# A change to a kernel

A Trainium2 kernel in raw Bass for eight cores. Each change is traced through the code before it is run; then its result is given, and at the end why.

## The inputs

From the reference program:

~~~python
kernel_name = 'mk_decoder_preln_d1_seqx_r4_006ba0'
~~~

The reference program's inputs, by name, type and shape, before any split over the cores:

~~~text
x: float32 [32, 128, 512]
ctx_512: float32 [32, 128, 128]
L0_attn_W_in: float32 [512, 1536]
L0_attn_b_in: float32 [1536]
L0_attn_W_out: float32 [512, 512]
L0_attn_b_out: float32 [512]
L0_attn_gamma: float32 [512]
L0_attn_beta: float32 [512]
L0_ffn_W_r: float32 [8, 512]
L0_ffn_b_r: float32 [8]
L0_ffn_W1: float32 [2048, 512]
L0_ffn_b1: float32 [2048]
L0_ffn_W2: float32 [512, 2048]
L0_ffn_b2: float32 [512]
L0_ffn_A1: float32 [8, 8, 512]
L0_ffn_B1: float32 [8, 2048, 8]
L0_ffn_A2: float32 [8, 8, 2048]
L0_ffn_B2: float32 [8, 512, 8]
~~~

## The kernel

This version passes the check below. Parts that the changes do not touch are left out, as marked.

~~~python
from contextlib import ExitStack
import numpy as np
import concourse.bass as bass
from concourse import mybir
F32 = mybir.dt.float32
F16 = mybir.dt.float16
ALU = mybir.AluOpType
ACT = mybir.ActivationFunctionType
AX = mybir.AxisListType
NCORES = 8
P = 128
BATCH, S, D = 32, 128, 512
ROWS = BATCH // NCORES
GB = 2
NG = ROWS // GB
T = GB * S
KC = D // P
F = 2048
FC = F // P
NH, KVH, DH = 32, 8, 16
HPG = NH // KVH
PAIRS = NH // 2
SLOT = 64
# ... lines 24 to 28 left out
SCORE_SCALE = DH ** -0.5
# ... lines 30 to 36 left out
SM = 2.0 ** 6
SH = 2.0 ** 4
RING = 4
# ... lines 40 to 42 left out
    def __init__(self, sem, per_group, by=1):
        self.sem, self.per_group, self.by = sem, per_group, by
    def count(self, g, k=None):
        k = self.per_group if k is None else k
        return g * (self.per_group * self.by) + k * self.by
class Chain:
    def __init__(self, eng, sig):
        self.eng, self.sig, self.g, self.n = eng, sig, 0, 0
# ... lines 51 to 55 left out
    def link(self, instruction):
        self.step(instruction)
        self.eng.wait_ge(self.sig.sem, self.sig.count(self.g, self.n))
    def end(self):
        assert self.n == self.sig.per_group, (self.sig.sem, self.n)
def build(nc, x_d, keys_d, ctx_d, kconst_d, w_in_d, cols_d, b_kv_d, w_out_d, b_out_d,
          a1r_d, b_r_d, w1t_d, w2t_d, b2_d, b1t_d, a2t_d, b2t_d, rope_d, kd_d, out_d):
    ctx = ExitStack()
    with ctx:
        def sb(name, shape, dt=F32):
            return ctx.enter_context(nc.sbuf_tensor(name, shape, dt))
        def sem(name):
            return ctx.enter_context(nc.semaphore(name))
        def sig(name, per_group, by=1):
            return Signal(sem(name), per_group, by)
        region_a = sb("w_in_and_w_out_then_w2", [P, 2 * FC * D], F16)
# ... lines 72 to 75 left out
        w1 = sb("w1", [P, 2, KC, F], F16)
        a1r = sb("a1r", [P, KC, 2, U1W], F16)
        a2 = sb("a2", [P, FC, 2, ER], F16)
        lb1h = sb("lb1h", [P, F], F16)
        lb1l = sb("lb1l", [ER, F], F16)
        lb2h = sb("lb2h", [P, D], F16)
        lb2l = sb("lb2l", [ER, D], F16)
# ... lines 83 to 91 left out
        idf = sb("idf", [P, P])
        idb = sb("idb", [P, P], F16)
# ... lines 94 to 97 left out
        ones16 = sb("ones16", [P, 1], F16)
# ... lines 99 to 109 left out
        junk = [t[:, 1, 0:D // 2].bitcast(F16) for t in xn1]
        def halves(flat):
            return flat.bitcast(F16).rearrange("p (a k t) -> p a k t", a=2, k=KC)
        xnT0 = sb("xnT0_then_h3T", [P, 2 * KC * T], F16)
# ... lines 114 to 119 left out
        EX = sb("EX", [P, 2, HPG * P])
        prs = [t.bitcast(F16).rearrange("p (b h n) -> p b h n", b=GB, h=2)
# ... lines 122 to 129 left out
        qas0 = sb("qas0", [P, 2, KC, T], F16)
# ... lines 131 to 134 left out
        t2s = ffn_scratch[:, 512:1024].bitcast(F16).rearrange("p (s a t) -> p s a t", s=2, a=2)
        HS = ffn_scratch[:, 1024:1536].rearrange("p (s t) -> p s t", s=2)
        def pairs(flat):
            return flat.bitcast(F16).rearrange("p (q t) -> p q t", t=P)
        QxT = [[pairs(KV0[:, 0, :, :].rearrange("p h n -> p (h n)")), pairs(t)]
               for t in (ffn_scratch[:, 0:1024], part_b(6))]
        ex = [EX[:, 0, :], EX[:, 1, :], *(Q2[:, i, :] for i in range(2))]
        exh, exl = ([t[:, i * HPG * P:(i + 1) * HPG * P] for t in ts for i in range(2)]
                    for ts in ((qas0[:, 0].rearrange("p k t -> p (k t)"), KV0[:, 1, 0, :].bitcast(F16)),
                               (qas0[:, 1].rearrange("p k t -> p (k t)"), ffn_scratch[:, 1024:1536].bitcast(F16))))
        keys = part_b(6)[:, 0:ROWS * S].rearrange("p (r t) -> p r t", r=ROWS)
        khl = part_b(6)[:, ROWS * S:].bitcast(F16).rearrange("p (a r t) -> p a r t", a=2, r=ROWS)
        kx = sb("kx", [P, GB, KVH, 2, P], F16)
        vst = sb("vst", [P, GB, P])
# ... lines 149 to 155 stand in the diff
        rt = sb("rt", [P, GB, U1W])
        lg = sb("lg", [P, GB, NE])
        top = sb("top", [P, 5, GB])
        sel = sb("sel", [P, 8, GB, NE])
        sume = sb("sume", [P, GB])
        rho = sb("rho", [P, GB])
        w1st = sb("w1st", [P, GB])
        rho1 = sb("rho1", [P, GB])
# ... lines 164 to 166 left out
        zz = routing[:, 2 * GB * ER:4 * GB * ER].bitcast(F16).rearrange("p (b k h e) -> p b k h e", b=GB, k=2, h=2)
        drho = routing[:, 4 * GB * ER:4 * GB * ER + GB * P].rearrange("p (b n) -> p b n", b=GB)
        zT = sb("zT", [P, 2, T], F16)
        rhoB = sb("rhoB", [P, T])
        hs = sb("hs", [P, 2, FC, T], F16)
        u2, us, z2f, z2g = (T2[:, i // 2, (i % 2) * GB * ER:(i % 2 + 1) * GB * ER].rearrange("p (b e) -> p b e", b=GB)
                            for i in range(4))
        z2s = sin[:, 0:GB * ER].bitcast(F16).rearrange("p (b h e) -> p b h e", b=GB, h=2)
        z2T = cos[:, 0:GB * P // 2].bitcast(F16).rearrange("p (b t) -> p b t", b=GB)
# ... lines 176 to 182 left out
        banks = [ctx.enter_context(nc.psum_tensor(f"bank{i}", [P, 512], F32)) for i in range(8)]
        FB, UB, AB = banks[0:2], banks[2], banks[3:8]
        YL = AB[0:2]
        HB = [[FB[0], AB[3], AB[4], FB[1]] + [(third, FB[0], FB[1])[(c - 4) % 3] for c in range(4, FC)] for third in (AB[0], AB[2])]
        UBv = UB[:, :].rearrange("p (b h e) -> p b h e", b=4, h=2)
        TURN_B = [[FB[0], FB[1]], [FB[0], FB[1]]]
        KV_B = [[[AB[3], AB[4]], [UB, AB[0]]], [[FB[0], FB[1]], [UB, AB[0]]]]
        Q_B = [[AB[1], AB[2]], [FB[0], FB[1]]]
        A_B = [AB[3], UB]
        Y_B = [[AB[4], AB[3]], [FB[0], FB[1]]]
# ... lines 193 to 234 left out
        qa_hi = sig("qa_high", GB)
        qa_lo = sig("qa_low", GB)
        y_ps = sig("y_in_psum", GB)
        x1_rdy = sig("x1_ready", GB)
        stats2 = sig("stats2_ready", GB)
        norm2 = sig("norm2_ready", GB)
        q2_rdy = sig("q_normed", GB)
        qx_hi = sig("qx_high", GB)
# ... lines 243 to 254 stand in the diff
        ex_hi_v = sig("exp_high_by_vector", KVH * GB // 2)
        ex_lo_v = sig("exp_low_by_vector", KVH * GB // 2)
        ex_lo_p = sig("exp_low_by_pool", KVH * GB // 2)
        pv_done = sig("pv_done", KVH * GB)
        on_rdy = sig("attention_normed", 2 * GB)
        x2_rdy = sig("x2_ready", 2 * GB)
        stats3 = sig("stats3_ready", GB)
        norm3 = sig("norm3_ready", GB)
# ... lines 263 to 268 left out
        rho_rdy = sig("rho_ready", 2 * GB)
        zz_rdy = sig("z_parts_ready", 1)
        zT_ps = sig("zT_in_psum", 1)
        zT_rdy = sig("zT_ready", 1)
        drho_rdy = sig("rho_diagonal_ready", GB)
        rho_ps = sig("rho_rows_in_psum", 1)
        rhoB_rdy = sig("rho_rows_ready", 1)
        dve_s1 = sig("vector_step_stats1", GB)
# ... lines 277 to 283 stand in the diff
        pool_x = sig("pool_step_x", 2 * GB)
        f1_ps = sig("hidden1_in_psum", FC)
        h1_rdy = sig("hidden1_ready", FC)
        f2_ps = sig("hidden2_in_psum", FC)
        h2_rdy = sig("hidden2_ready", FC)
        t2_rdy = sig("weighted2_ready", FC)
        t2_hi = sig("weighted2_high", FC)
        t2_lo = sig("weighted2_low", FC)
# ... lines 292 to 322 left out
        W_OUT = 2 * KC
        BEFORE_W2 = n_pieces - KC
        POOL_PIECES = [W_OUT + 4, W_OUT + 5]
        slot_of = [0, 1, 2, 3, 5, 6, 7, 8, 4, 9, 10, 11, 4, 13, 12, 13, 12, 14, 15, 4, 14]
        def staged(i, rows=P):
            shape = pieces[i][1]
            place, first, _ = stages[slot_of[i]]
            v = places[place][0:rows, first:first + int(np.prod(shape))]
# ... lines 331 to 345 left out
        def _(sp):
            def load_piece(i):
                if i >= BEFORE_W2:
                    sp.wait_ge(x1_rdy.sem, x1_rdy.count(NG - 1))
                if split_before(i):
                    wait_split(sp, split_before(i))
                for (r0, r1), src in pieces[i][0]:
                    sp.dma_start(staged(i)[r0:r1], src).then_inc(s_stage[slot_of[i]], 16)
            def spread_keys(g):
                for a in range(2):
                    for i, part in enumerate((0, 0, 1)):
# ... lines 357 to 362 stand in the diff
                load_piece(i)
                if i == 1:
                    sp.dma_start(X[:, 1, :, :], x_d[GB:2 * GB].rearrange("b s d -> s b d")).then_inc(x_in[1], 16)
            sp.dma_start(bkv[:, :], b_kv_d.partition_broadcast(P)).then_inc(s_bkv, 16)
            for i in range(KC, W_OUT):
                load_piece(i)
            sp.dma_start(rope[:, :, :], rope_d).then_inc(s_rope, 16)
            load_piece(W_OUT)
            sp.dma_start(keys[:, :, :], keys_d.rearrange("b n t -> n b t")).then_inc(s_kc, 16)
            sp.dma_start(bout[:, :], b_out_d.partition_broadcast(P)).then_inc(s_rows, 16)
            sp.dma_start(b2b[:, :], b2_d.partition_broadcast(P)).then_inc(s_rows, 16)
            sp.dma_start(brb[:, :], b_r_d.partition_broadcast(P)).then_inc(s_rows, 16)
            for i in range(W_OUT + 1, W_OUT + 6):
                load_piece(i)
            sp.wait_ge(s_khi, 1)
            sp.wait_ge(s_klo, 1)
            sp.dma_start(kd_d.rearrange("a b n t -> n a b t"), khl[:, :, :, :]).then_inc(s_kd, 16)
            sp.dma_start(vst[:, :, :], ctx_d[0:GB].rearrange("b t n -> t b n")).then_inc(v_in.sem, 16)
            sp.wait_ge(s_pconst, N_PCONST)
            for a in range(2):
                at = a * SLOT + 3 * DH
# ... lines 384 to 397 stand in the diff
                    sp.dma_start(out_d[g * GB + b], OUT[:, b, :]).then_inc(out_st.sem, 16)
            sp.wait_ge(out_st.sem, out_st.count(NG - 1))
        @block.gpsimd
        def _(pool):
            for i, v in enumerate((EPS, -0.5, -1.0, SA)):
                pool.memset(small[:, i, :], v).then_inc(s_pconst, 1)
            pool.memset(idf[:, :], 0.0).then_inc(s_pconst, 1)
            pool.memset(idb[:, :], 0.0).then_inc(s_pconst, 1)
            pool.wait_ge(s_pconst, N_PCONST - 4)
            for m in (idf, idb):
# ... lines 408 to 410 left out
            n1, l1, xc, turned = Chain(pool, pool_n1), Chain(pool, pool_l1), Chain(pool, pool_x), Chain(pool, pool_rot)
            def rsqrt(chain, dst, src, scratch):
                n = src.shape[-1]
                chain.link(pool.tensor_tensor(scratch, src, small[:, 0, 0:n], ALU.add))
                return pool.tensor_tensor(dst, scratch, small[:, 1, 0:n], ALU.pow)
            def low_weights(i, part=0, parts=1):
                low = pieces[i][3]
                rows, n = low.shape[0], pieces[i][1][0] // parts
                cs = slice(part * n, (part + 1) * n)
                pool.wait_ge(s_hi, i + 1)
                made = pool.tensor_tensor(low[:, cs], staged(i, rows)[:, cs], pieces[i][2][0:rows, cs], ALU.subtract)
                if part == parts - 1:
                    made.then_inc(s_lo_p, 1)
            def norm_scales(g):
# ... lines 425 to 428 left out
                n1.link(pool.tensor_tensor(n[:, 7, :], var, small[:, 0, :], ALU.add))
                n1.link(pool.tensor_tensor(n[:, 2, :], n[:, 7, :], small[:, 0, :], ALU.mult))
                n1.link(pool.tensor_tensor(n[:, 3, :], n[:, 2, :], var, ALU.add))
                pool.tensor_tensor(n[:, 4, :], n[:, 3, :], small[:, 1, :], ALU.pow).then_inc(norm1.sem, 1)
                n1.link(pool.tensor_tensor(n[:, 0, :], n[:, 7, :], small[:, 1, :], ALU.pow))
                n1.link(pool.tensor_tensor(n[:, 1, :], n[:, 0, :], mean, ALU.mult))
# ... lines 435 to 440 left out
            def rotate_parts(g, b):
# ... lines 442 to 445 left out
                turned.link(pool.tensor_tensor(by_cos, kv, cos.unsqueeze(1).to_broadcast([P, 2, ROT]), ALU.mult))
                for o in range(2):
                    turned.link(pool.tensor_tensor(by_sin[:, :, o::2], KV[g][:, b, :, 1 - o:ROT:2],
# ... lines 449 to 457 left out
            def token_weights(g, b):
                w = wn[:, g, b:b + 1]
                pool.wait_ge(norms.sem, norms.count(g, 2 * (b + 1)))
                l1.link(pool.tensor_tensor(w, ss[:, g, b, 0:1], ss[:, g, b, 1:2], ALU.mult))
                l1.link(pool.tensor_tensor(w, w, small[:, 1, 0:1], ALU.pow))
                pool.tensor_tensor(w, w, small[:, 3, 0:1], ALU.mult).then_inc(wn_rdy.sem, 1)
            def query_norm(g, b):
                pool.wait_ge(stats2.sem, stats2.count(g, b + 1))
                rsqrt(xc, nrm[:, g, 8, b:b + 1], mv[:, g, 1, b, 1:2], nrm[:, g, 7, b:b + 1]).then_inc(norm2.sem, 1)
            def low_exp(g, b, u):
# ... lines 468 to 472 left out
                pool.tensor_tensor(exl[i], ex[i], exh[i], ALU.subtract).then_inc(ex_lo_p.sem, 1)
            def ffn_norm(g, b):
                pool.wait_ge(stats3.sem, stats3.count(g, b + 1))
                rsqrt(xc, nrm[:, g, 9, b:b + 1], mv[:, g, 2, b, 1:2], nrm[:, g, 10, b:b + 1]).then_inc(norm3.sem, 1)
            def low_weighted(g, c):
# ... lines 478 to 481 left out
                pool.tensor_tensor(t2s[:, s, 1, :], T2[:, s, :], t2s[:, s, 0, :], ALU.subtract).then_inc(t2_lo.sem, 1)
# ... lines 483 to 485 left out
            pool.memset(Qx[0], 0.0).then_inc(s_pconst, 1)
# ... lines 487 to 497 left out
            xc.begin(0)
            l1.begin(1)
            query_norm(0, 0)
            low_weights(W_OUT + 4, 0, 4)
            query_norm(0, 1)
            for part in (1, 2):
                low_weights(W_OUT + 4, part, 4)
# ... lines 505 to 507 left out
            low_weights(W_OUT + 4, 3, 4)
            low_weights(W_OUT + 5)
            wait_split(pool, W_OUT + 5)
# ... lines 511 to 521 left out
            xc.end()
            xc.begin(1)
# ... lines 524 to 532 left out
            xc.end()
# ... lines 534 to 536 left out
        def _(act):
# ... lines 538 to 582 left out
            def high_values(g, b):
                act.wait_ge(v_in.sem, v_in.count(g))
                if g:
                    act.wait_ge(pv_done.sem, pv_done.count(g - 1, KVH * (b + 1)))
                act.activation(vx[:, b, :, 0:DH], vst[:, b, :].rearrange("p (g e) -> p g e", g=KVH), ACT.Copy, scale=SQ).then_inc(v_hi.sem, 1)
            def high_query(g, b):
                act.wait_ge(q2_rdy.sem, q2_rdy.count(g, b + 1))
                if g:
                    act.wait_ge(qxT_ps.sem, qxT_ps.count(0))
# ... lines 592 to 599 stand in the diff
                n = KVH * b + u
                act.wait_ge(st_ps.sem, st_ps.count(g, n + 1))
                if n >= RING:
                    low = ex_lo_v if n % 2 else ex_lo_p
                    act.wait_ge(low.sem, low.count(g, (n - RING) // 2 + 1))
                act.activation(ex[n % RING], AB[1 + u % 2][:, :], ACT.Exp, scale=SCORE_SCALE / (SQ * SQ), bias=lnsa[:, :]).then_inc(ex_rdy.sem, 1)
            def high_exp(g, b, u):
                n = KVH * b + u
                act.wait_ge(ex_rdy.sem, ex_rdy.count(g, n + 1))
# ... lines 609 to 611 left out
            def high_h3(g, b):
                act.wait_ge(h3T_ps.sem, h3T_ps.count(g, b + 1))
                act.activation(h3T[:, 0, :, b * S:(b + 1) * S], AB[b][:, :].rearrange("p (k t) -> p k t", k=KC), ACT.Copy, scale=SX).then_inc(h3_hi.sem, 1)
# ... lines 615 to 640 left out
            for i in range(KC, W_OUT):
                high_weights(i)
            scale_xn(1, 0)
            wait_split(act, W_OUT)
# ... lines 645 to 649 left out
            high_weights(W_OUT)
            kv_norms(0, 1)
            high_keys()
            make_base(0)
            scale_q(0, 0)
            high_product(0, 1)
            for i in range(W_OUT + 1, W_OUT + 4):
                high_weights(i)
            scale_q(0, 1)
            scale_weights(W_OUT + 4)
            act.wait_ge(s_pconst, N_PCONST)
# ... lines 661 to 681 stand in the diff
                if n % 2:
                    high_exp(0, *divmod(n - 1, KVH))
                if n == 0:
                    high_product(1, 1)
                if n == 1:
                    scale_q(1, 0)
                if n == 5:
                    high_weights(W_OUT + 8)
# ... lines 690 to 693 left out
            router_exps(0)
            high_weights(BEFORE_W2)
            for c in range(FC + 2):
                if c < FC:
                    gelu(0, c, H1, f1_ps, h1_rdy, hs_rdy)
                if c < GB:
                    high_query(1, c)
                if c >= 2:
# ... lines 702 to 710 stand in the diff
                    high_weights(BEFORE_W2 + 1 + W2_HIGH.index(c))
            for n in range(GB * KVH):
                exps(1, *divmod(n, KVH))
                if n % 2:
                    high_exp(1, *divmod(n - 1, KVH))
            high_h3(1, 0)
            high_h3(1, 1)
            router_exps(1)
# ... lines 719 to 728 left out
        def _(dve):
            dve.memset(ones[:, :], 1.0).then_inc(s_const, 1)
            dve.memset(vx[:, :, :, DH:DH + 1], SQ).then_inc(s_const, 1)
# ... lines 732 to 736 left out
            l1, xc, ff, turned = Chain(dve, dve_l1), Chain(dve, dve_x), Chain(dve, dve_ff), Chain(dve, dve_rot)
            def low_weights(i, part=0, parts=1):
                loads, shape, hi, lo, scale = pieces[i]
                rows, n = lo.shape[0], shape[0] // parts
                cs = slice(part * n, (part + 1) * n)
                dve.wait_ge(s_hi, i + 1)
                low = dve.scalar_tensor_tensor(lo[:, cs], staged(i, rows)[:, cs], scale, hi[0:rows, cs], ALU.mult, ALU.subtract)
                if part == parts - 1:
                    low.then_inc(s_lo, 1)
            def low_keys():
                dve.wait_ge(s_khi, 1)
                dve.scalar_tensor_tensor(khl[:, 1], keys[:, :, :], SQ, khl[:, 0], ALU.mult, ALU.subtract).then_inc(s_klo, 1)
            def stats(chain, g, norm, b, sig_):
                chain.link(dve.bn_stats(stat[:, g, b, :], X[:, g, b, :]))
# ... lines 751 to 756 left out
            def norm_x(g):
                dve.wait_ge(norm1.sem, norm1.count(g))
                for b in range(GB):
                    dve.tensor_scalar(xn1[g][:, b, :], X[:, g, b, :], mv[:, g, 0, b, 0:1], nrm[:, g, 4, b:b + 1], ALU.subtract, ALU.mult).then_inc(xn_rdy.sem, 1)
            def low_xn(g, b):
                dve.wait_ge(xn_hi.sem, xn_hi.count(g, b + 1))
                bs = slice(b * S, (b + 1) * S)
                dve.scalar_tensor_tensor(xnT[g][:, 1, :, bs], xn1[g][:, b, :].rearrange("p (k t) -> p k t", k=KC), SX, xnT[g][:, 0, :, bs], ALU.mult, ALU.subtract).then_inc(xn_lo.sem, 1)
# ... lines 765 to 784 left out
            def low_product(g, b):
                dve.wait_ge(pr_hi.sem, pr_hi.count(g, b + 1))
                dve.scalar_tensor_tensor(prs[g][:, b, 1, :], KV[g][:, b, 0, :], wn[:, g, b:b + 1], prs[g][:, b, 0, :], ALU.mult, ALU.subtract).then_inc(pr_lo.sem, 1)
            def make_a(g, b):
                dve.wait_ge(a_ps.sem, a_ps.count(g, b + 1))
                l1.link(dve.tensor_scalar(asum[:, g, b, :], A_B[g][:, b * KC:(b + 1) * KC],
                                          (1.0 - IDENTITY_WEIGHT) / SA, IDENTITY_WEIGHT, ALU.mult, ALU.add))
                l1.link(dve.tensor_scalar(acol[:, g, b, :], asum[:, g, b, :], SQ / (SX * SW), None, ALU.mult))
                dve.scalar_tensor_tensor(bqa[:, g, b, :], asum[:, g, b, :], SQ, bq, ALU.mult, ALU.mult).then_inc(a_rdy.sem, 1)
            def split_qa(g, b):
# ... lines 795 to 798 left out
                dve.tensor_tensor(qas[g][:, 1, :, bs], QA[g][:, b], qas[g][:, 0, :, bs], ALU.subtract).then_inc(qa_lo.sem, 1)
# ... lines 800 to 806 left out
            def make_query(g, b):
                dve.wait_ge(norm2.sem, norm2.count(g, b + 1))
                dve.tensor_scalar(Q2[:, b, :], X[:, g, b, :], mv[:, g, 1, b, 0:1], nrm[:, g, 8, b:b + 1], ALU.subtract, ALU.mult).then_inc(q2_rdy.sem, 1)
            def low_values(g, b):
                dve.wait_ge(v_hi.sem, v_hi.count(g, b + 1))
                dve.scalar_tensor_tensor(vx[:, b, :, DH + 1:], vst[:, b, :].rearrange("p (g e) -> p g e", g=KVH), SQ,
                                         vx[:, b, :, 0:DH], ALU.mult, ALU.subtract).then_inc(v_lo.sem, 1)
            def low_query(g, b):
# ... lines 815 to 836 stand in the diff
                if n >= RING:
                    dve.wait_ge(pv_done.sem, pv_done.count(g, n - RING + 1))
                i = n % RING
                dve.tensor_copy(exh[i], ex[i]).then_inc(ex_hi_v.sem, 1)
                dve.wait_ge(ex_hi_v.sem, ex_hi_v.count(g, n // 2 + 1))
                dve.tensor_tensor(exl[i], ex[i], exh[i], ALU.subtract).then_inc(ex_lo_v.sem, 1)
            def divide_values(g, b, h):
                dve.wait_ge(pv_done.sem, pv_done.count(g, KVH * b + HPG * (h + 1)))
                acc = AB[3 + h][:, 0:NH // 2 * (DH + 1)].rearrange("p (h e) -> p h e", e=DH + 1)
                xc.link(dve.reciprocal(rl[:, h, :].unsqueeze(2), acc[:, :, DH:DH + 1]))
                dve.tensor_tensor(ON[:, h, :].rearrange("p (h e) -> p h e", e=DH), acc[:, :, 0:DH],
                                  rl[:, h, :].unsqueeze(2).to_broadcast([P, NH // 2, DH]), ALU.mult).then_inc(on_rdy.sem, 1)
# ... lines 849 to 852 left out
            def stats_x2(g, b):
                dve.wait_ge(x2_rdy.sem, x2_rdy.count(g, 2 * (b + 1)))
                stats(xc, g, 2, b, stats3)
            def make_h3(g, b):
                dve.wait_ge(norm3.sem, norm3.count(g, b + 1))
                dve.tensor_scalar(XN[:, b, :], X[:, g, b, :], mv[:, g, 2, b, 0:1], nrm[:, g, 9, b:b + 1], ALU.subtract, ALU.mult).then_inc(h3_rdy.sem, 1)
            def low_h3(g, b):
                dve.wait_ge(h3_hi.sem, h3_hi.count(g, b + 1))
                bs = slice(b * S, (b + 1) * S)
                dve.scalar_tensor_tensor(h3T[:, 1, :, bs], AB[b][:, :].rearrange("p (k t) -> p k t", k=KC), SX, h3T[:, 0, :, bs], ALU.mult, ALU.subtract).then_inc(h3_lo.sem, 1)
            def spread(v):
                return v.unsqueeze(2).to_broadcast([P, GB, NE])
            def first_of(logits, top_, mask):
                xc.link(dve.tensor_tensor(sel[:, 0], logits, spread(top_), ALU.is_equal))
                xc.link(dve.tensor_tensor(sel[:, 1], sel[:, 0], descend[:, :].unsqueeze(1).to_broadcast([P, GB, NE]), ALU.mult))
                xc.link(dve.tensor_reduce(top[:, 3, :].unsqueeze(2), sel[:, 1], AX.X, ALU.max))
                xc.link(dve.tensor_tensor(mask, sel[:, 1], spread(top[:, 3, :]), ALU.is_equal))
            def read_router(g, b):
                dve.wait_ge(u1_ps.sem, u1_ps.count(g, b + 1))
                xc.link(dve.tensor_reduce(rt[:, b, :].unsqueeze(2), AB[0][:, b * 2 * U1W:(b + 1) * 2 * U1W].rearrange("p (h w) -> p w h", h=2), AX.X, ALU.add))
            def rank(g):
                xc.link(dve.scalar_tensor_tensor(lg[:, :, :], rt[:, :, ER:U1W], 1.0 / (SX * SW), brb[:, :].unsqueeze(1).to_broadcast([P, GB, NE]), ALU.mult, ALU.add))
                xc.step(dve.tensor_reduce(top[:, 1, :].unsqueeze(2), lg[:, :, :], AX.X, ALU.max, negate=True))
                xc.link(dve.tensor_reduce(top[:, 0, :].unsqueeze(2), lg[:, :, :], AX.X, ALU.max))
                first_of(lg[:, :, :], top[:, 0, :], sel[:, 2])
                xc.link(dve.scalar_tensor_tensor(sel[:, 3], sel[:, 2], -HUGE, lg[:, :, :], ALU.mult, ALU.add))
                dve.tensor_reduce(top[:, 2, :].unsqueeze(2), sel[:, 3], AX.X, ALU.max).then_inc(top_rdy.sem, 1)
            def route(g):
# ... lines 881 to 886 left out
                xc.step(masked(0, 2))
                xc.link(dve.tensor_tensor(sel[:, 5], sel[:, 4], sel[:, 2], ALU.subtract))
                xc.link(masked(1, 5))
                xc.link(dve.tensor_scalar(zz[:, :, :, 0, :], zf[:, :, :, :], 1.0 / SW, None, ALU.mult))
                dve.scalar_tensor_tensor(zz[:, :, :, 1, :].rearrange("p b k e -> p (b k) e"), zf[:, :, :, :].rearrange("p b k e -> p (b k) e"), 1.0 / SW,
                                         zz[:, :, :, 0, :].rearrange("p b k e -> p (b k) e"), ALU.mult, ALU.subtract).then_inc(zz_rdy.sem, 1)
                dve.wait_ge(rho_rdy.sem, rho_rdy.count(g))
                for b in range(GB):
                    dve.tensor_scalar(drho[:, b, :], idf[:, :], rho[:, b:b + 1], None, ALU.mult).then_inc(drho_rdy.sem, 1)
            def finish_routing(g):
                dve.wait_ge(zT_ps.sem, zT_ps.count(g))
                dve.tensor_copy(zT[:, :, :], AB[0][:, 0:T].bitcast(F16).rearrange("p (k t) -> p k t", k=2)).then_inc(zT_rdy.sem, 1)
                dve.wait_ge(rho_ps.sem, rho_ps.count(g))
                dve.tensor_scalar(rhoB[:, :], AB[1][:, 0:T], SH, None, ALU.mult).then_inc(rhoB_rdy.sem, 1)
                dve.wait_ge(rhoB_rdy.sem, rhoB_rdy.count(g))
            def expert_weights(g):
                ff.begin(g)
                ff.step(dve.tensor_scalar(rho1[:, :], rho[:, :], 1.0, None, ALU.add))
                ff.link(dve.reciprocal(w1st[:, :], sume[:, :]))
                ff.link(dve.tensor_tensor(both[:, :], rho1[:, :], w1st[:, :], ALU.mult))
                ff.link(dve.tensor_scalar(w1st[:, :], w1st[:, :], 1.0 / (SH * SW), None, ALU.mult))
# ... lines 908 to 919 left out
            def low_sum(g, c):
                dve.wait_ge(hs_hi.sem, hs_hi.count(g, c + 1))
                dve.tensor_tensor(hs[:, 1, c, :], HS[:, c % 2, :], hs[:, 0, c, :], ALU.subtract).then_inc(hs_lo.sem, 1)
            def adapter_out(g):
# ... lines 924 to 926 left out
                ff.link(dve.tensor_reduce(T2[:, 0, :].rearrange("p (b e) -> p b e", e=ER).unsqueeze(3),
# ... lines 928 to 931 left out
                ff.link(masked(z2f[:, :, :], us[:, :, :], 2))
                ff.link(masked(z2g[:, :, :], u2[:, :, :], 5))
                ff.link(dve.tensor_tensor(z2f[:, :, :], z2f[:, :, :], z2g[:, :, :], ALU.add))
                ff.link(dve.tensor_scalar(z2s[:, :, 0, :], z2f[:, :, :], 1.0 / SW, None, ALU.mult))
                dve.scalar_tensor_tensor(z2s[:, :, 1, :], z2f[:, :, :], 1.0 / SW, z2s[:, :, 0, :], ALU.mult, ALU.subtract).then_inc(z2_rdy.sem, 1)
            def keep_z2(g):
                dve.wait_ge(z2T_ps.sem, z2T_ps.count(g))
                dve.tensor_copy(z2T[:, :, :], UB[:, 0:GB * S // 2].bitcast(F16).rearrange("p (b t) -> p b t", b=GB)).then_inc(z2T_rdy.sem, 1)
# ... lines 940 to 964 left out
            for i in range(KC, W_OUT):
# ... lines 966 to 974 left out
            low_weights(W_OUT)
# ... lines 976 to 978 left out
            for i in range(W_OUT + 1, W_OUT + 3):
# ... lines 980 to 982 left out
            l1.begin(1)
            xc.begin(0)
            make_x1(0, 0)
            stats_x1(0, 0)
            split_qa(0, 1)
            dve.wait_ge(s_pconst, N_PCONST)
            make_query(0, 0)
            low_weights(W_OUT + 3)
# ... lines 991 to 997 stand in the diff
                take_max(0, 0, u)
# ... lines 999 to 1020 stand in the diff
                    split_exp(0, *divmod(n, KVH))
                if n == 1:
                    low_product(1, 1)
                if n == 4:
                    split_qa(1, 0)
                if n == 5:
                    make_a(1, 1)
                if n == 7:
                    end_row(0, 0, 0)
                if n == 2:
                    low_weights(W_OUT + 7)
                if n == 10:
                    low_weights(W_OUT + 8)
# ... lines 1034 to 1057 left out
            read_router(0, 1)
            rank(0)
            route(0)
            xc.end()
            finish_routing(0)
            xc.begin(1)
            for b in range(GB):
                make_query(1, b)
            expert_weights(0)
# ... lines 1067 to 1076 stand in the diff
                        take_max(1, c // 4 - 1, u)
                if c >= 2:
                    low_sum(0, c - 2)
                if c in (4, 6):
                    low_values(1, c // 2 - 2)
                if 1 <= c <= FC:
                    weigh_hidden(0, c - 1)
                if c in W2_LOW:
                    i, half = divmod(W2_LOW.index(c), 2)
                    low_weights(BEFORE_W2 + i, half, 2)
# ... lines 1087 to 1116 left out
            xc.end()
# ... lines 1118 to 1134 left out
        def _(pe):
# ... lines 1136 to 1142 left out
            def turn(src, b, bank, src_count, done):
                pe.wait_ge(*src_count)
                for k in range(KC):
                    last = pe.transpose(bank[:, k * P:(k + 1) * P], src[:, b, k * P:(k + 1) * P], idf[:, :])
                last.then_inc(done.sem, 1)
            def turn_xn(g, b):
                if g:
                    pe.wait_ge(xg_rdy.sem, xg_rdy.count(0, b + 1))
                turn(xn1[g], b, TURN_B[g][b], (xn_rdy.sem, xn_rdy.count(g, b + 1)), xnT_ps)
            def turn_h3(g, b):
# ... lines 1153 to 1156 left out
                turn(XN, b, AB[b], (h3_rdy.sem, h3_rdy.count(g, b + 1)), h3T_ps)
# ... lines 1158 to 1177 left out
            def project_q(g, c):
                if c % 2 == 0:
                    if g == 0:
                        wait_split(pe, W_OUT)
# ... lines 1182 to 1201 left out
            def project_y(g, b, chunks):
                if chunks[0] == 0:
                    pe.wait_ge(qa_lo.sem, qa_lo.count(g, b + 1))
                    if g == 0:
                        wait_split(pe, W_OUT + 1)
                        pe.wait_ge(kv_rdy.sem, kv_rdy.count(0, 2))
                        if b:
                            pe.wait_ge(a_rdy.sem, a_rdy.count(0))
                    else:
                        pe.wait_ge(qa_rdy.sem, qa_rdy.count(1))
                for c in chunks:
                    for xp, wp in PASSES:
                        last = mm(Y_B[g][b][:, :], qas[g][:, xp, c, b * S:(b + 1) * S], w_out[:, wp, c, :],
# ... lines 1215 to 1230 stand in the diff
                    pe.wait_ge(rhoB_rdy.sem, rhoB_rdy.count(0))
                for q in range(PAIRS):
                    dst = AB[1 + q // 8][:, :].bitcast(F16)[:, (q % 8) * P:(q % 8 + 1) * P]
# ... lines 1234 to 1239 stand in the diff
                if u == 0:
                    pe.wait_ge(qxT_a.sem, qxT_a.count(g, b + 1))
                    pe.wait_ge(kx_in.sem, kx_in.count(g))
                    pe.wait_ge(s_kconst, 32)
                    if (g, b) == (0, 0):
                        pe.wait_ge(x1_rdy.sem, x1_rdy.count(0))
                    if (g, b) == (1, 0):
                        pe.wait_ge(h2_rdy.sem, h2_rdy.count(0, 3))
                if u == 4:
                    pe.wait_ge(qxT_b.sem, qxT_b.count(g, b + 1))
                if n >= 2:
                    pe.wait_ge(max_done.sem, max_done.count(g, n - 1))
                for q in range(2):
                    last = mm(bank[:, q * 2 * P:(q + 1) * 2 * P], QxT[g][b][:, 2 * u + q, :],
                              kx[:, b, u, :, :].rearrange("p h t -> p (h t)"), start=True, stop=True)
                last.then_inc(sc_ps.sem, 1)
# ... lines 1256 to 1261 stand in the diff
                    pe.wait_ge(ex_rdy.sem, ex_rdy.count(g, n - 1))
                for a in range(2):
                    last = mm(AB[1 + u % 2][:, a * 2 * P:(a + 1) * 2 * P], kx[:, b, u, a, :],
                              QxT[g][b][:, 2 * u:2 * u + 2, :].rearrange("p q t -> p (q t)"), start=True, stop=True)
                last.then_inc(st_ps.sem, 1)
            def weigh_values(g, b, u):
# ... lines 1268 to 1274 stand in the diff
                pe.wait_ge(low.sem, low.count(g, n // 2 + 1))
                high = ex_hi_v if n % 2 else ex_hi_a
                pe.wait_ge(high.sem, high.count(g, n // 2 + 1))
                for a in range(2):
                    for q in range(2):
                        at = (HPG * (u % 4) + 2 * q + a) * (DH + 1)
                        out = AB[3 + u // 4][:, at:at + DH + 1]
                        cs = slice((a * 2 + q) * P, (a * 2 + q + 1) * P)
                        hi, lo = exh[n % RING][:, cs], exl[n % RING][:, cs]
                        mm(out, hi, vx[:, b, u, 0:DH + 1], start=True, stop=False, skip_group_check=True)
                        mm(out[:, 0:DH], hi, vx[:, b, u, DH + 1:], start=False, stop=False, skip_group_check=True)
                        last = mm(out, lo, vx[:, b, u, 0:DH + 1], start=False, stop=True, skip_group_check=True)
                last.then_inc(pv_done.sem, 1)
            def adapter_and_router(g, b):
                pe.wait_ge(h3_lo.sem, h3_lo.count(g, b + 1))
                at = b * 2 * U1W
                bs = slice(b * S, (b + 1) * S)
                for k in range(KC):
                    mm(AB[0][:, at:at + 2 * U1W], h3T[:, 0, k, bs], a1r[:, k, :, :].rearrange("p h w -> p (h w)"),
                       start=(k == 0), stop=False, skip_group_check=True)
                    last = mm(AB[0][:, at:at + U1W], h3T[:, 1, k, bs], a1r[:, k, 0, :], start=False, stop=(k == KC - 1), skip_group_check=True)
                last.then_inc(u1_ps.sem, 1)
            def turn_routing(g):
                pe.wait_ge(zz_rdy.sem, zz_rdy.count(g))
                for k in range(2):
                    for b in range(GB):
                        dst = AB[0][:, 0:T].bitcast(F16)[:, (k * GB + b) * S:(k * GB + b + 1) * S]
# ... lines 1302 to 1304 left out
                for b in range(GB):
                    last = mm(AB[1][:, b * S:(b + 1) * S], ones[:, :], drho[:, b, :], start=True, stop=True)
                last.then_inc(rho_ps.sem, 1)
            def hidden(g, c):
                if c == 0:
                    pe.wait_ge(h3_lo.sem, h3_lo.count(g))
                    if g == 0:
                        wait_split(pe, BEFORE_W2)
# ... lines 1313 to 1334 left out
            def down(c, at, hi, lo, first):
                mm(UB[:, at:at + 2 * ER], hi, a2[:, c, :, :].rearrange("p h e -> p (h e)"), start=first, stop=False, skip_group_check=True)
                return mm(UB[:, at:at + ER], lo, a2[:, c, 0, :], start=False, stop=(c == FC - 1), skip_group_check=True)
# ... lines 1338 to 1356 left out
            def width_out(g, b, c):
                if b == 0 and c % KC == 0:
                    wait_split(pe, BEFORE_W2 + c // KC + 1)
# ... lines 1360 to 1370 left out
            def turn_z2(g):
                pe.wait_ge(z2_rdy.sem, z2_rdy.count(g))
                for b in range(GB):
                    dst = UB[:, 0:GB * S // 2].bitcast(F16)[:, b * S:(b + 1) * S]
# ... lines 1375 to 1382 left out
            keep_warm(AB[0], WARM_UP[0])
            turn_xn(0, 0)
            turn_xn(0, 1)
            keep_warm(AB[0], WARM_UP[1])
# ... lines 1387 to 1391 left out
            project_kv(0, 1, 1)
            project_q(0, 0)
            project_q(0, 1)
            sum_tokens(0, 0)
            project_q(0, 2)
            project_q(0, 3)
            project_kv(1, 0, 0)
            project_y(0, 0, range(KC))
# ... lines 1400 to 1424 stand in the diff
                if n >= LAG:
                    weigh_values(0, *divmod(n - LAG, KVH))
                if n == 3:
                    sum_tokens(1, 1)
                if 12 <= n < 12 + KC:
                    project_y(1, 0, [n - 12])
                if n == 17:
                    turn_h3(0, 0)
            project_y(1, 1, range(KC))
            wait_split(pe, W_OUT + 2)
# ... lines 1435 to 1439 left out
            keep_warm(AB[1], WARM_UP[2])
# ... lines 1441 to 1449 left out
            for c in range(FC + 2):
                at = divmod(2 * (c - 4), KVH)
                if AHEAD + 3 <= c < FC:
                    hidden(0, c)
                if 4 <= c < 12:
                    scores_for_max(1, *at)
# ... lines 1456 to 1460 left out
                    second_hidden(0, c - 1)
                if c >= FC:
                    w2_next(W2_BESIDE[0])
                if c == 1:
                    hidden(0, AHEAD + 1)
                if c >= 3:
                    second_down(0, c - 3)
                if c >= 4:
# ... lines 1469 to 1477 stand in the diff
                    hidden(0, AHEAD + 2)
            second_down(0, FC - 1)
            w2_next(W2_BESIDE[0])
            for n in range(GB * KVH + LAG):
                if n < GB * KVH:
                    shifted_scores(1, *divmod(n, KVH))
                if n >= LAG:
                    weigh_values(1, *divmod(n - LAG, KVH))
# ... lines 1486 to 1538 left out
def kernel(**inputs):
# ... lines 1540 to 1545 left out
    kconst = np.zeros((DH, GB, KVH, S), np.float16)
    kconst[0:2] = SM
# ... lines 1548 to 1575 left out
    args.append(nc.dram_tensor("keys_split", (2, ROWS, P, S), F16, kind="Internal").ap())
# ... lines 1577 to 1580 left out
~~~

## The check

Each version is built for the chip and then run in the instruction-level simulator with its race detector on. The run must end, and the outputs must be finite and agree with the reference within bounds. A version can fail by a data race, a semaphore race, a deadlock, NaN or inf, wrong values, a read of memory that it has not written, or a refusal by the build. The simulator fills memory that was never written with NaN and refuses most reads of bytes that still belong to an earlier tile. The race detector takes semaphore waits and drains, with what follows from them, as order. Queue order serves between TensorE's matmuls and transposes, except in the row-tile case below; on another engine it does not order a compute instruction's write after an earlier compute instruction's read, whatever the distance. It also counts as data races, when nothing orders them, two engines on one PSUM bank and 32-partition quadrant, reads included; two matmuls from different row tiles of one tiling mode into one bank and quadrant; and two Pool instructions in which different Q7 cores both read or both write the same 16 partitions, the cores being counted from each operand's start partition. A wait on an engine's compute instruction covers its earlier compute instructions. Most reads of SBUF or PSUM bytes last written under another tensor's name are refused, padding included.

## Change 1, to the kernel above

~~~diff
--- before.py
+++ after.py
@@ -149,7 +149,8 @@
         vx = sb("vx", [P, GB, KVH, 2 * DH + 1], F16)
         Qx0 = sb("Qx0", [P, NH, SLOT], F16)
         Qx = [Qx0[:, :, :], XN[:, :, :].rearrange("p b n -> p (b n)").bitcast(F16).rearrange("p (h e) -> p h e", h=NH)]
-        negm = sb("negm", [P, GB, NH])
+        negm = sb("negm", [P, GB, 2, PAIRS])
+        mT = sb("mT", [NH, GB, 2, P], F16)
         fence = sb("fence", [P, 1])
         table_load = sb("table_load", [P, 1])
         rl = sb("rl", [P, 2, NH // 2])
@@ -243,12 +244,14 @@
         qx_lo = sig("qx_low", GB)
         v_hi = sig("v_high", GB)
         v_lo = sig("v_low", GB)
-        qxT_ps = sig("qxT_in_psum", 4 * GB)
-        qxT_a = sig("qxT_first_half", 2 * GB)
-        qxT_b = sig("qxT_second_half", 2 * GB)
+        qxT_ps = sig("qxT_in_psum", 2 * GB)
+        qxT_a = sig("qxT_first_half", GB)
+        qxT_b = sig("qxT_second_half", GB)
         sc_ps = sig("scores_for_max_in_psum", KVH * GB)
         max_done = sig("max_taken", KVH * GB)
-        mp_rdy = sig("max_parts_ready", GB)
+        mT_ps = sig("max_rows_in_psum", GB)
+        mT_rdy = sig("max_rows_split", GB)
+        mT_in = sig("max_rows_in_queries", 4 * GB, 16)
         st_ps = sig("shifted_scores_in_psum", KVH * GB)
         ex_rdy = sig("exp_ready", KVH * GB)
         ex_hi_a = sig("exp_high_by_scalar", KVH * GB // 2)
@@ -277,7 +280,7 @@
         dve_l1 = sig("vector_step_l1", 2 * GB)
         dve_rot = sig("vector_step_rotation", 3)
         dve_s2 = sig("vector_step_stats2", GB)
-        dve_x = sig("vector_step_x", 30 - GB)
+        dve_x = sig("vector_step_x", 29 - GB)
         pool_n1 = sig("pool_step_norm1", NORM_STEPS)
         pool_l1 = sig("pool_step_l1", 2 * GB)
         pool_rot = sig("pool_step_rotation", 3)
@@ -357,6 +360,12 @@
                         at = a * SLOT + i * DH
                         sp.dma_start(kx[at:at + DH, :, :, a, :],
                                      kd_d[part, g * GB:(g + 1) * GB].rearrange("b (g d) t -> d b g t", d=DH)).then_inc(kx_in.sem, 16)
+            def store_max(g, b):
+                sp.wait_ge(mT_rdy.sem, mT_rdy.count(g, b + 1))
+                for a in range(2):
+                    for i in range(2):
+                        at = a * SLOT + 3 * DH + i
+                        sp.dma_start(QxT[g][b][at:at + 1, :, :], mT[a * PAIRS:(a + 1) * PAIRS, b, i, :]).then_inc(mT_in.sem, 16)
             sp.dma_start(cols[:, :], cols_d).then_inc(s_cols, 16)
             sp.dma_start(X[:, 0, :, :], x_d[0:GB].rearrange("b s d -> s b d")).then_inc(x_in[0], 16)
             for i in range(KC):
@@ -384,14 +393,19 @@
                 sp.dma_start(kx[at:at + DH, :, :, a, :], kconst_d).then_inc(s_kconst, 16)
             sp.wait_ge(s_kd, 16)
             spread_keys(0)
-            for i in range(W_OUT + 6, BEFORE_W2):
-                load_piece(i)
+            load_piece(W_OUT + 6)
+            store_max(0, 0)
+            load_piece(W_OUT + 7)
+            store_max(0, 1)
+            load_piece(W_OUT + 8)
             sp.wait_ge(v_lo.sem, v_lo.count(0))
             sp.dma_start(vst[:, :, :], ctx_d[GB:2 * GB].rearrange("b t n -> t b n")).then_inc(v_in.sem, 16)
             sp.wait_ge(st_ps.sem, st_ps.count(0))
             spread_keys(1)
             for i in range(BEFORE_W2, n_pieces):
                 load_piece(i)
+            for b in range(GB):
+                store_max(1, b)
             for g in range(NG):
                 for b in range(GB):
                     sp.wait_ge(out_rdy.sem, out_rdy.count(g, b + 1))
@@ -592,8 +606,8 @@
                     act.wait_ge(h3T_ps.sem, h3T_ps.count(0))
                 act.activation(Qx[b].rearrange("p h (s e) -> p h s e", e=DH)[:, :, 0:3:2, :],
                                Q2[:, b, :].rearrange("p (h e) -> p h e", h=NH).unsqueeze(2).to_broadcast([P, NH, 2, DH]), ACT.Copy, scale=SQ).then_inc(qx_hi.sem, 1)
-            def second_queries(g, b, turn):
-                act.wait_ge(qxT_ps.sem, qxT_ps.count(g, 2 * (2 * turn + b) + 2))
+            def second_queries(g, b):
+                act.wait_ge(qxT_ps.sem, qxT_ps.count(g, 2 * b + 2))
                 src = AB[2][:, :].bitcast(F16).rearrange("p (q t) -> p q t", t=P)
                 act.activation(QxT[g][b][:, PAIRS // 2:, :], src, ACT.Copy).then_inc(qxT_b.sem, 1)
             def exps(g, b, u):
@@ -661,21 +675,19 @@
             act.wait_ge(s_const, N_CONST)
             high_query(0, 0)
             high_weights(W_OUT + 4)
-            second_queries(0, 0, 0)
+            second_queries(0, 0)
             high_query(0, 1)
             kv_norms(1, 0)
             make_base(1)
             scale_weights(W_OUT + 5)
             high_weights(W_OUT + 5)
-            second_queries(0, 1, 0)
+            second_queries(0, 1)
             wait_split(act, W_OUT + 5)
             high_product(1, 0)
             high_values(0, 0)
             high_values(0, 1)
-            second_queries(0, 0, 1)
             kv_norms(1, 1)
             high_weights(W_OUT + 6)
-            second_queries(0, 1, 1)
             high_weights(W_OUT + 7)
             for n in range(GB * KVH):
                 exps(0, *divmod(n, KVH))
@@ -702,9 +714,8 @@
                     high_hidden(0, c - 2)
                 if 1 <= c <= FC:
                     gelu(0, c - 1, H2, f2_ps, h2_rdy, t2_rdy)
-                for b, turn, at in ((0, 0, 3), (1, 0, 5), (0, 1, 10), (1, 1, 14)):
-                    if c == at:
-                        second_queries(1, b, turn)
+                if c in (3, 5):
+                    second_queries(1, c // 2 - 1)
                 if c in (2, 4):
                     high_values(1, c // 2 - 1)
                 if c in W2_HIGH:
@@ -815,22 +826,23 @@
                 if g:
                     dve.wait_ge(qxT_ps.sem, qxT_ps.count(0))
                     dve.wait_ge(h3T_ps.sem, h3T_ps.count(0))
-                xc.link(dve.memset(Qx[b][:, :, 3 * DH:SLOT if b else 3 * DH + 2], 0.0))
+                if b:
+                    xc.link(dve.memset(Qx[b][:, :, 3 * DH:SLOT], 0.0))
                 dve.wait_ge(qx_hi.sem, qx_hi.count(g, b + 1))
                 dve.scalar_tensor_tensor(Qx[b][:, :, DH:2 * DH], Q2[:, b, :].rearrange("p (h e) -> p h e", h=NH), SQ, Qx[b][:, :, 0:DH], ALU.mult, ALU.subtract).then_inc(qx_lo.sem, 1)
-            def first_queries(g, b, turn):
-                dve.wait_ge(qxT_ps.sem, qxT_ps.count(g, 2 * (2 * turn + b) + 1))
+            def first_queries(g, b):
+                dve.wait_ge(qxT_ps.sem, qxT_ps.count(g, 2 * b + 1))
                 src = AB[1][:, :].bitcast(F16).rearrange("p (q t) -> p q t", t=P)
                 dve.tensor_copy(QxT[g][b][:, 0:PAIRS // 2, :], src).then_inc(qxT_a.sem, 1)
             def take_max(g, b, u):
                 dve.wait_ge(sc_ps.sem, sc_ps.count(g, KVH * b + u + 1))
-                dve.tensor_reduce(negm[:, b, HPG * u:HPG * (u + 1)], AB[3 + u % 2][:, :].rearrange("p (h t) -> p h t", h=HPG),
+                dve.tensor_reduce(negm[:, b, :, 2 * u:2 * u + 2].rearrange("p a q -> p q a"), AB[3 + u % 2][:, :].rearrange("p (q a t) -> p q a t", q=2, a=2),
                                   AX.X, ALU.max, negate=True).then_inc(max_done.sem, 1)
             def split_max(g, b):
-                dve.wait_ge(max_done.sem, max_done.count(g, KVH * (b + 1)))
-                hi, lo = (Qx[b][:, :, 3 * DH + i] for i in range(2))
-                xc.link(dve.tensor_scalar(hi, negm[:, b, :], 1.0 / SM, None, ALU.mult))
-                dve.scalar_tensor_tensor(lo, negm[:, b, :], 1.0 / SM, hi, ALU.mult, ALU.subtract).then_inc(mp_rdy.sem, 1)
+                dve.wait_ge(mT_ps.sem, mT_ps.count(g, b + 1))
+                rows = (AB[1], AB[3])[b][0:NH, 0:P]
+                xc.link(dve.tensor_scalar(mT[:, b, 0, :], rows, 1.0 / SM, None, ALU.mult))
+                dve.scalar_tensor_tensor(mT[:, b, 1, :], rows, 1.0 / SM, mT[:, b, 0, :], ALU.mult, ALU.subtract).then_inc(mT_rdy.sem, 1)
             def split_exp(g, b, u):
                 n = KVH * b + u
                 dve.wait_ge(ex_rdy.sem, ex_rdy.count(g, n + 1))
@@ -991,7 +1003,7 @@
             low_query(0, 0)
             make_x1(0, 1)
             stats_x1(0, 1)
-            first_queries(0, 0, 0)
+            first_queries(0, 0)
             make_query(0, 1)
             bias_kv(1, 0)
             for u in range(KVH):
@@ -999,22 +1011,19 @@
                 if u == 1:
                     low_query(0, 1)
                 if u == 4:
-                    first_queries(0, 1, 0)
+                    first_queries(0, 1)
                 if u == 5:
                     bias_kv(1, 1)
-            split_max(0, 0)
             for u in range(KVH):
                 take_max(0, 1, u)
-                if u == 0:
-                    first_queries(0, 0, 1)
                 if u == 1:
+                    split_max(0, 0)
                     low_product(1, 0)
                 if u in (2, 3):
                     low_values(0, u - 2)
                 if u == 6:
                     make_a(1, 0)
             split_max(0, 1)
-            first_queries(0, 1, 1)
             low_weights(W_OUT + 6)
             for n in range(GB * KVH):
                 if n % 2:
@@ -1067,10 +1076,9 @@
             for c in range(FC + 2):
                 if c in (1, 2):
                     low_query(1, c - 1)
-                for b, turn, at in ((0, 0, 3), (1, 0, 5), (0, 1, 10), (1, 1, 14)):
-                    if c == at:
-                        first_queries(1, b, turn)
-                if c in (8, 12):
+                if c in (3, 5):
+                    first_queries(1, c // 2 - 1)
+                if c in (10, 14):
                     split_max(1, c // 4 - 2)
                 if 4 <= c < 12:
                     for u in (2 * (c % 4), 2 * (c % 4) + 1):
@@ -1215,16 +1223,12 @@
                                   start=(c == 0 and (xp, wp) == PASSES[0]), stop=(c == KC - 1 and (xp, wp) == PASSES[-1]))
                 if chunks[-1] == KC - 1:
                     last.then_inc(y_ps.sem, 1)
-            def turn_queries(g, b, turn_):
-                t = 2 * turn_ + b
-                if turn_ == 0:
-                    pe.wait_ge(qx_lo.sem, qx_lo.count(g, b + 1))
-                    pe.wait_ge(qx_hi.sem, qx_hi.count(g, b + 1))
-                else:
-                    pe.wait_ge(mp_rdy.sem, mp_rdy.count(g, b + 1))
-                if t:
-                    pe.wait_ge(qxT_a.sem, qxT_a.count(g, t))
-                    pe.wait_ge(qxT_b.sem, qxT_b.count(g, t))
+            def turn_queries(g, b):
+                pe.wait_ge(qx_lo.sem, qx_lo.count(g, b + 1))
+                pe.wait_ge(qx_hi.sem, qx_hi.count(g, b + 1))
+                if b:
+                    pe.wait_ge(qxT_a.sem, qxT_a.count(g, b))
+                    pe.wait_ge(qxT_b.sem, qxT_b.count(g, b))
                 elif g == 0:
                     pe.wait_ge(qa_rdy.sem, qa_rdy.count(0))
                 else:
@@ -1234,6 +1238,11 @@
                     last = pe.transpose(dst, Qx[b][:, 2 * q:2 * q + 2, :].rearrange("p h e -> p (h e)"), idb[:, :])
                     if q % 8 == 7:
                         last.then_inc(qxT_ps.sem, 1)
+            def turn_max(g, b):
+                pe.wait_ge(max_done.sem, max_done.count(g, KVH * (b + 1)))
+                if b == 0:
+                    pe.wait_ge(qxT_a.sem, qxT_a.count(g))
+                pe.transpose((AB[1], AB[3])[b][0:NH, 0:P], negm[:, b, :, :].rearrange("p a q -> p (a q)"), idf[:, :]).then_inc(mT_ps.sem, 1)
             def scores_for_max(g, b, u):
                 n = KVH * b + u
                 bank = AB[3 + u % 2]
@@ -1256,6 +1265,7 @@
             def shifted_scores(g, b, u):
                 n = KVH * b + u
                 if u == 0:
+                    pe.wait_ge(mT_in.sem, mT_in.count(g, 4 * (b + 1)))
                     pe.wait_ge(qxT_a.sem, qxT_a.count(g))
                     pe.wait_ge(qxT_b.sem, qxT_b.count(g))
                 if n >= 2:
@@ -1268,7 +1278,7 @@
                 n = KVH * b + u
                 if u == 0:
                     pe.wait_ge(v_lo.sem, v_lo.count(g, b + 1))
-                    pe.wait_ge(max_done.sem, max_done.count(g))
+                    pe.wait_ge(mT_rdy.sem, mT_rdy.count(g))
                 if u % 4 == 0 and b:
                     pe.wait_ge(on_rdy.sem, on_rdy.count(g, u // 4 + 1))
                 low = ex_lo_v if n % 2 else ex_lo_p
@@ -1400,25 +1410,25 @@
             sum_tokens(0, 1)
             project_kv(1, 0, 1)
             project_y(0, 1, range(KC))
-            turn_queries(0, 0, 0)
+            turn_queries(0, 0)
             project_kv(1, 1, 0)
             for u in range(KVH):
                 scores_for_max(0, 0, u)
                 if u == 1:
                     project_kv(1, 1, 1)
                 if u == 3:
-                    turn_queries(0, 1, 0)
+                    turn_queries(0, 1)
                 if u in (4, 6):
                     project_q(1, u // 2 - 2)
             for u in range(KVH):
                 scores_for_max(0, 1, u)
-                if u == 0:
-                    turn_queries(0, 0, 1)
+                if u == 1:
+                    turn_max(0, 0)
                 if u in (1, 3):
                     project_q(1, 2 + u // 2)
                 if u == 4:
                     sum_tokens(1, 0)
-            turn_queries(0, 1, 1)
+            turn_max(0, 1)
             for n in range(GB * KVH + LAG):
                 if n < GB * KVH:
                     shifted_scores(0, *divmod(n, KVH))
@@ -1469,9 +1479,10 @@
                     sum_down(0, c - 4)
                 if 4 <= c < 12:
                     scores_for_max(1, at[0], at[1] + 1)
-                for b, turn_, at in ((0, 0, 2), (1, 0, 4), (0, 1, 9), (1, 1, 13)):
-                    if c == at:
-                        turn_queries(1, b, turn_)
+                if c in (2, 4):
+                    turn_queries(1, c // 2 - 1)
+                if c in (9, 13):
+                    turn_max(1, c // 4 - 2)
                 if c == 2:
                     keep_warm(UB, WARM_UP[3])
                 if c == 3:
~~~

### Trace

1. The diff, in its order.
 - Buffers: `negm` becomes [P, GB, 2, PAIRS]; new `mT` is [32, GB, 2, P] fp16, 1,024 B per partition.
 - Signals: `qxT_ps` 8→4, `qxT_a` and `qxT_b` 4→2. `mp_rdy` goes. New are `mT_ps` (2), `mT_rdy` (2) and `mT_in` (8 per group, by 16). `dve_x` goes 28→27.
 - SP: new `store_max` sends four row DMAs per (g, b). For g=0 they sit around `load_piece(W_OUT + 7)`, for g=1 after all pieces.
 - ACT: `second_queries` has no second turn.
 - DVE: `low_query` clears only `Qx[1]`; `first_queries` has one turn; `take_max` permutes `negm`; `split_max` reads PSUM rows of AB[1] or AB[3].
 - PE: `turn_queries` has one turn, new `turn_max`, a `mT_in` wait in `shifted_scores`, a `mT_rdy` wait in `weigh_values`.
 - Loop positions change in all programs.

2. Chain count. `low_query` linked once per b, two per group; now only b=1 does. `split_max` still links once. The total falls by one: 30-GB to 29-GB. This agrees.

3. Are the zero columns of `Qx[0]` written? `pool.memset(Qx[0], 0.0)` increments `s_pconst`, and ACT and DVE both wait for `N_PCONST` before group 0's queries. Columns 48 to 63 of `Qx[0]` are then touched by nobody in either group. `Qx[1]` shares bytes with XN and is cleared at `3 * DH:SLOT` each group. The transposes therefore put zeros in partitions 48–63 and 112–127 of `QxT`, and the max scores see finite zeros there.

4. Layout. `scores_for_max` writes columns q*256 + a*128 + t. `take_max` views them as (q a t) and reduces to [P, 2, 2], in order q, a. The output `negm[:, b, :, 2u:2u+2]` rearranged "p a q -> p q a" has the same order. For u=0 these are pairs 0 and 1, for u=7 pairs 14 and 15. The transpose gives row a*16+q. `store_max` takes rows a*16 to a*16+15 into partition a*64+48+i: 48, 49, 112, 113. `kconst[0:2] = SM` stands at `a * SLOT + 3 * DH`, the same partitions. Values match: (max/SM) times SM. The destination is [1, 16, 128] and the source [16, 128]: 2,048 elements each, in the same order, but of different rank; whether the builder takes that is not shown.

5. Operand legality. The transpose reads fp32 `negm` [128, 32] and fp32 `idf`, and writes [32, 128] fp32, 512 B within one bank. The DVE instructions have one PSUM input each; the second input, `mT[:, b, 0, :]`, is SBUF and starts in quadrant 0. Both are legal, and the hi part is linked before the lo part reads it.

6. PSUM banks. `turn_max(0,0)` waits `qxT_a.count(0)` = 2, so `first_queries(0,1)` has left AB[1]. `split_max(0,0)` reads AB[1]; the next write there is `shifted_scores(0,0,0)`, behind `mT_in` >= 64, whose DMAs themselves follow `mT_rdy`. `turn_max(0,1)` writes AB[3] behind `max_done` 16, and `weigh_values` at u=0 waits `mT_rdy.count(g)` = 2 before it writes AB[3]. In group 1 `turn_max` stands at c=9 and 13: `max_done` 8 of the group comes from c=4..7 and 16 from c=8..11. `split_max` at c=10 and 14 gives b = 0 and 1. The banks are closed.

7. Could SP stall the pipeline? `store_max(0,0)` waits for `split_max(0,0)`, which DVE reaches after `take_max(0,1,1)`; PE issues `turn_max(0,0)` after `scores_for_max(0,1,1)`. Neither needs piece W_OUT+7. `split_max(0,1)` precedes DVE's `low_weights(W_OUT + 6)`, and piece W_OUT+6 is already issued. No printed cycle appears. For g=1 the stores follow all pieces, whose splits lie in the c loop or before it as far as printed.

8. Reuse of `QxT` and `mT`. The DMAs into `QxT[0][0]` come after `mT_rdy`, hence after `mT_ps`, hence after `turn_max` waited for all eight maxima of that b; the earlier matmul reads are complete. `mT` in group 1 is rewritten after PE waited `mT_in` = 128 at `shifted_scores(0,1,0)`, and `turn_max(1,0)` follows on PE. These accesses are ordered.

9. What does `mT_in` >= 64 prove? The lines are `pe.wait_ge(mT_in.sem, mT_in.count(g, 4 * (b + 1)))` and `.then_inc(mT_in.sem, 16)`. For (0,0) the wait is 64, meant as the four DMAs of b=0. The DMAs of b=1 add to the same semaphore, up to 128. Does anything hold them until b=0's have landed or until the 64 wait has passed? SP runs `store_max(0, 0)`, `load_piece(W_OUT + 7)`, `store_max(0, 1)`. The second waits only `mT_rdy` >= 2, set by `split_max(0,1)`, which needs `turn_max(0,1)`. On PE, `turn_max(0, 1)` stands before the loop whose first trip is `shifted_scores(0,0,0)` with the 64 wait. So b=1's issue never depends on that wait. No printed line on DVE, ACT or SP waits on `mT_in`.

10. Could the queue order the two sets? "DMA: Bandwidth & Descriptors" in the Trainium skill says completion is not FIFO per issuing engine, and that a wait on a semaphore shared by two DMAs in flight can be met by the later one's increments. Three b=0 DMAs (48) and one b=1 DMA (16) give 64 while a b=0 row is unwritten. The matmul would then read `QxT[0][0]` beside the DMA's write, also a data race. The piece load between waits at most on a split of an older piece, not on those stores.

11. Group 1 repeats it: `store_max(1,0)` and `(1,1)` are back to back, and `shifted_scores(1,0,0)` waits 128+64=192. PE has issued `turn_max(1,1)` at c=13, before that wait, so b=1's four DMAs may supply increments. Other shared DMA semaphores differ: `s_kconst` waits 32, its full total, `kx_in` waits a whole group, and the second group's keys stand behind `st_ps.count(0)`.

12. Weighing. Layout, banks, zero columns and chain counts hold. The partial wait on `mT_in` has no ordering against b=1's increments in either group, whatever the timing. The unordered data read is a consequence of the same wait. The forecast is a semaphore race at the first `mT_in` wait; the smaller doubts are the rank difference and a data race being named first.

Verdict before the run: it fails with a semaphore race (chance of passing: 10 in 100).

### Result

The version failed with a semaphore race.

~~~text
SemaphoreRace: SP (I-107) increments semaphore 178:max_rows_in_queries from 64 to 80 and is not ordered after PE (I-2600)'s wait for it >= 64, which can be met by SP (I-99) (incremented it to 16), SP (I-100) (incremented it to 32), SP (I-101) (incremented it to 48), SP (I-102) (incremented it to 64) and also by SP (I-100) (incremented it to 32), SP (I-101) (incremented it to 48), SP (I-102) (incremented it to 64) and this update: on hardware the wait may pass after either.
~~~

## Trying a fix

Step 9 found this: PE (I-2600) is the `mT_in` wait for 64, SP (I-99) to (I-102) are `store_max(0, 0)`, and SP (I-107), 64 to 80, opens `store_max(0, 1)`. The repair must hold each b=1 set behind b=0's full count, in both groups, without another semaphore.

~~~diff
--- before.py
+++ after.py
@@ -363,4 +363,6 @@
             def store_max(g, b):
                 sp.wait_ge(mT_rdy.sem, mT_rdy.count(g, b + 1))
+                if b:
+                    sp.wait_ge(mT_in.sem, mT_in.count(g, 4 * b))
                 for a in range(2):
                     for i in range(2):
~~~

SP now waits for 64 and, in group 1, for 192 before b=1's DMAs, so their increments follow those that PE's waits count. Group 1's first set already follows PE's wait for 128 through `turn_max(1, 0)` and `mT_rdy`. SP waits only for DMAs it has issued, so no cycle arises, and no total changes. What remains is a fault hidden behind the first, perhaps on a bank used in left-out lines. Chance of passing: 86 in 100.

The patched version passed the check.

The pass confirms the missing order on `mT_in` in the simulator; the patched version was not run on a chip. The patch cures the fault but orders more than needed: `store_max(g, 1)` no longer overlaps the landing of b=0's rows, and SP's later loads wait too. The "must hold" before the patch is too strong even without another semaphore: PE could wait at b=0 for the group's full count, or b=1's DMAs could be issued after PE's wait. A semaphore for each b would also do. No fault hidden in left-out lines showed.

## Why change 1 failed

The rule that decides the case is on the Trainium skill's page "DMA: Bandwidth & Descriptors": completion is not FIFO per issuing engine, so a partial total on a semaphore shared by DMAs in flight together does not tell which of them have landed. Before the change no DMA carried the maxima: `mp_rdy` ordered a second turn of the queries on PE. On a chip, PE might read a `QxT[0][0]` row without its maximum part; that is not run.

The trace in hindsight. Step 9 decided it, with step 10's arithmetic. Step 11's recount for group 1 also holds; the message names only the group 0 wait. One line of step 1 is false, without weight for the verdict: loop positions do not change in all programs, since the diff leaves the Pool program as it was.

The patched version leaves the rest of the change alone, so its pass settles step 4's doubt for the check: the [1, 16, 128] destination with a [16, 128] source builds. It also agrees with steps 2, 3, 5, 6 and 8 in the simulator. Step 7 rested partly on left-out lines about the splits of the pieces, as it said for group 1; the patched version ends without a deadlock, even with the added wait on SP. No data race was reported once the wait for b=0 could be met by b=0's rows alone.

To carry over. When several DMAs add to one semaphore and a wait asks for part of their total, check that every DMA beyond that part is issued only after the wait, or after the earlier ones have landed; issue order on SP does not supply this.
